# A change to a kernel

A Trainium2 kernel in Tile. Each change is traced through the code before it is run; then its result is given, and at the end why.

## The inputs

The reference program's inputs, by name, type and shape:

~~~text
x: float32 [6250, 256]
src: int32 [200000]
dst: int32 [200000]
edge_attr_128: float32 [200000, 128]
L0_gnn_W_edge: float32 [128, 256]
L0_gnn_b_edge: float32 [256]
L0_gnn_W1: float32 [256, 256]
L0_gnn_b1: float32 [256]
L0_gnn_W2: float32 [256, 256]
L0_gnn_b2: float32 [256]
L0_gnn_eps: float32 []
L0_gnn_gamma: float32 [256]
L0_gnn_beta: float32 [256]
L1_gnn_W: float32 [4, 256, 64]
L1_gnn_att: float32 [4, 128]
~~~

## The kernel

This version passes the check below. Parts that the changes do not touch are left out, as marked.

~~~python
from contextlib import ExitStack
import concourse.bass as bass
import concourse.tile as tile
from concourse import mybir
F32 = mybir.dt.float32
F32R = mybir.dt.float32r
BF16 = mybir.dt.bfloat16
I32 = mybir.dt.int32
AF = mybir.ActivationFunctionType
OP = mybir.AluOpType
AX = mybir.AxisListType
ET = mybir.EngineType
ds = bass.ds
PSUM = bass.MemoryType.PSUM
DRAM = bass.MemoryType.DRAM
P = 128
S = 14
D = 256
H = 4
F = 64
ZW = H * (F + 1)
ZR = ZW + H
WX = D + 2 * H + 1
EW = 3 * H // 2 + 1
LN_EPS = 1e-5
BN_EPS = 1e-5
SLOPE = 0.01
NEG = -1000.0
BIG = 1e30
XB_FROM = 8
TB = 4
LEAD = 2
LOOK = 3
RING = 5
YB = 8
SHORT = 7
XTB = 4
FIRST = 384
CH = 512
IN_RANGE = "the value is an id of a node, which the kinds of inputs bound"
def dram_view(ap, offset, dims):
    return bass.AP(tensor=ap.tensor, offset=ap.offset + offset, ap=dims)
def group_starts(nsub):
    return list(range(0, nsub, S)) + [nsub]
def gnn(ctx, tc, io, N, E):
    nc = tc.nc
    NSUB = -(-E // P)
    gs = group_starts(NSUB)
    G = len(gs) - 1
    KT = max(1, sum(t >= NSUB - 24 for t in gs[1:-1]))
    GU = NSUB // S
    GB = min(XB_FROM, G)
    NB = -(-N // P)
    NW = (NB + 1) * P
    SP_ = S * P
    def groups(g):
        return range(gs[g], gs[g + 1])
    def rows(t):
        return min(P, E - t * P)
    const = ctx.enter_context(tc.tile_pool(name="const", bufs=1))
    dram = ctx.enter_context(tc.tile_pool(name="dram", bufs=1, space=DRAM))
    z_tab = dram.tile([N, ZR], F32, name="z_tab")
    ed_tab = dram.tile([NW, EW], F32, name="ed_tab")
    xb_tab = dram.tile([N, D], F32, name="xb_tab")
    hT_tab = dram.tile([D, NW], F32, name="hT_tab")
    pen_tab = dram.tile([G, 3 * (P + 1)], F32, name="pen_tab")
    dl_tab = dram.tile([NSUB, P], BF16, name="dl_tab")
    nc.scalar.preload_act_table_set("natural_log_exp_and_others")
    src_sb = const.tile([P, NSUB], I32, name="src_sb")
    n0 = gs[1]
    nc.sync.dma_start(src_sb[:, :n0], io["src_p"][:, :n0])
    we_sb = const.tile([P, D], F32, name="we_sb")
    nc.scalar.dma_start(we_sb, io["W_edge"])
    be_bc = const.tile([P, D], F32, name="be_bc")
    nc.scalar.dma_start(be_bc, io["b_edge"].rearrange("o d -> (o d)").partition_broadcast(P))
    gf_i = const.tile([P, 2 * G], I32, name="gf_i")
    nc.scalar.dma_start(gf_i, io["gfl"].partition_broadcast(P))
    consts = const.tile([P, 2 * P + 1], F32, name="consts")
# ... lines 79 to 82 left out
    bias3 = const.tile([3, 2, D], BF16, name="bias3")
    def bias_rows(row):
        be3 = row[:1, :3 * D // 2].bitcast(BF16).rearrange("p (c d) -> p c d", c=3)
        br = row[:1, 2 * D:3 * D]
        nc.vector.tensor_copy(be3[:, 0], be_bc[:1])
        nc.vector.tensor_sub(br, be_bc[:1], be3[:, 0])
        nc.vector.tensor_copy(be3[:, 1], br)
        nc.vector.tensor_sub(be3[:, 2], br, be3[:, 1])
        for c in range(3):
            for i in range(2):
                nc.scalar.dma_start(bias3[c:c + 1, i], be3[:, c])
    nil = const.tile([P, 1, 1], F32, name="nil")
    nc.vector.memset(nil, 0.0)
    ones3 = const.tile([3, P], BF16, name="ones3")
    nc.vector.memset(ones3, 1.0)
    gf = const.tile([P, 2 * G], F32, name="gf")
    nc.vector.tensor_copy(gf, gf_i)
    first, last = gf[:, :G], gf[:, G:]
    dloc = const.tile([P, NSUB], F32, name="dloc")
    pen_f = const.tile([P, NSUB + 1], F32, name="pen_f")
    RG = 10
# ... lines 104 to 106 left out
    vio = const.tile([P, 2 * len(parts) + 8], F32, name="vio")
    nc.vector.memset(vio, 0.0)
    def minus_first(out, dst_i, firsts):
        k = firsts.shape[1]
        w = dst_i.shape[1]
        nc.vector.tensor_tensor(out.rearrange("p (g s) -> p g s", g=k), dst_i.rearrange("p (g s) -> p g s", g=k),
                                firsts.unsqueeze(2).to_broadcast([P, k, w // k]), op=OP.subtract)
    def positions(r, pool):
        c0, c1, firsts = parts[r]
        dst_i = pool.tile([P, RG * S], I32, tag="dst_i", name="dst_i")[:, :c1 - c0]
        nc.sync.dma_start(dst_i, io["dst_p"][:, c0:c1])
        yield
        yield
        minus_first(dloc[:, c0:c1], dst_i, firsts)
    def order(r, pool):
        c0, c1, _ = parts[r]
        dst_i = pool.tile([P, RG * S], I32, tag="dst_i", name="dst_i2")[:, :c1 - c0]
        nc.sync.dma_start(dst_i, io["dst_p"][:, c0:c1])
        dnx_i = pool.tile([P, RG * S], I32, tag="dnx_i", name="dnx_i")[:, :c1 - c0]
# ... lines 126 to 128 left out
        lf = pool.tile([P, RG * S], F32, tag="lf", name="lf")[:, :c1 - c0]
# ... lines 130 to 133 left out
    w1_sb = const.tile([P, 2, D], F32, name="w1_sb")
    w2_sb = const.tile([P, 2, D], F32, name="w2_sb")
    cols = const.tile([P, 4, 2], F32, name="cols")
    b1_c, b2_c, ga_c, bt_c = (cols[:, i, :] for i in range(4))
    ope = const.tile([P, 1], F32, name="ope")
    eps_c = const.tile([P, 1], F32, name="eps_c")
    fpart = const.tile([P, G], F32, name="fpart")
    eqn = const.tile([P, G], F32, name="eqn")
    ohlast = const.tile([P, G], F32, name="ohlast")
    negs = const.tile([P, 1], F32, name="negs")
    gout = const.tile([1, G], I32, name="gout")
    oidx = const.tile([P, KT], I32, name="oidx")
    trips = const.tile([1, 1], I32, name="trips")
    nbs = const.tile([P, G], F32, name="nbs")
    rnb = const.tile([P, G], F32, name="rnb")
    keep0 = const.tile([P, G], F32, name="keep0")
    whole0 = const.tile([P, G], F32, name="whole0")
    span_i = const.tile([1, G], I32, name="span_i")
    opem = const.tile([P, G], F32, name="opem")
    g_sum = const.tile([P, 2, G], F32, name="g_sum")
    g_mean = const.tile([P, 2, G], F32, name="g_mean")
    g_sq = const.tile([P, 2, G], F32, name="g_sq")
    wc = const.tile([P, 2, WX], F32, name="wc")
    def load_rest():
        if G > 1:
            nc.sync.dma_start(src_sb[:, n0:], io["src_p"][:, n0:])
        nc.scalar.dma_start(w1_sb, io["W1"].rearrange("(k p) f -> p k f", p=P))
        nc.scalar.dma_start(w2_sb, io["W2"].rearrange("(k p) f -> p k f", p=P))
        nc.scalar.dma_start(cols, io["cols"].rearrange("p (a c) -> p a c", c=2))
        nc.scalar.dma_start(ope, io["eps"].partition_broadcast(P))
# ... lines 164 to 187 left out
    def tables(psum, wk):
# ... lines 189 to 192 left out
        dg = wk.tile([P, G], F32, tag="hw", name="dg")
# ... lines 194 to 203 left out
        vsum = wk.tile([P, 1], F32, tag="vsum", name="vsum")
        nc.vector.tensor_reduce(vsum, vio, axis=AX.X, op=OP.add)
        nc.sync.dma_start(wc[:, :, :D], io["W_h"].rearrange("(k p) f -> p k f", p=P))
        att = wk.tile([P, 2, D], F32, tag="tt", name="att", bufs=1)
# ... lines 208 to 210 left out
        ws = wk.tile([P, D], F32, tag="ag", name="ws")
# ... lines 212 to 217 left out
        ones_m = wk.tile([P, P], F32, tag="mk", name="ones_m")
        nc.vector.memset(ones_m, 1.0 / D)
        nc.vector.memset(wc[:, :, WX - 1:], 1.0 / D)
        pm = psum.tile([P, WX - 1], F32, tag="pt", name="pm")
# ... lines 222 to 226 left out
        pv = psum.tile([1, 1], F32, tag="pt", name="pv")
        nc.tensor.matmul(pv, vsum, ones_m[:, :1], start=True, stop=True)
        yield
        tf = wk.tile([1, 1], F32, tag="vsum", name="tf")
        nc.vector.tensor_scalar(tf, pv, 0.0, None, op0=OP.is_gt)
        nc.vector.tensor_copy(trips, tf)
    def break_columns():
        h = NSUB // 2
        for c0, c1 in ((1, h), (h, NSUB)):
            nc.vector.tensor_tensor(pen_f[:, c0:c1], dloc[:, c0:c1], dloc[:, c0 - 1:c1 - 1], op=OP.not_equal)
            nc.vector.tensor_scalar(pen_f[:, c0:c1], pen_f[:, c0:c1], -BIG, None, op0=OP.mult)
            yield
        nc.vector.memset(pen_f[:, :GU * S].rearrange("p (g s) -> p g s", s=S)[:, :, 0], -BIG)
        for g in range(GU, G):
            nc.vector.memset(pen_f[:, gs[g]:gs[g] + 1], -BIG)
        nc.vector.memset(pen_f[:, NSUB:], -BIG)
    def break_rows(psum, wk):
        gi = wk.tile([P, 2], I32, tag="gi", name="gi", bufs=1)
# ... lines 245 to 248 left out
        fl = wk.tile([P, 2, G], F32, tag="fl", name="fl", bufs=1)
# ... lines 250 to 255 left out
        pr = psum.tile([P, 2, P], F32, tag="pt", name="pr")
# ... lines 257 to 259 left out
        gf2 = wk.tile([P, 2], F32, tag="gf2", name="gf2", bufs=1)
        nc.vector.tensor_copy(gf2, gi)
        fx = wk.tile([P, P + 1], F32, tag="fx", name="fx", bufs=1)
        lx = wk.tile([P, P + 1], F32, tag="lx", name="lx", bufs=1)
# ... lines 264 to 268 left out
        pen = wk.tile([P, 3, P + 1], F32, tag="pen", name="pen", bufs=1)
# ... lines 270 to 275 left out
    def place_rows(t0, psum, wk):
        w = min(P, NSUB - t0)
        pr = psum.tile([P, P], F32, tag="pt", name="pr2")
        nc.tensor.transpose(pr[:w], dloc[:, t0:t0 + w], ident)
        yield
        yield
        pb = wk.tile([P, P], BF16, tag="pb", name="pb")
        nc.scalar.copy(pb[:w], pr[:w])
        nc.sync.dma_start(dl_tab[t0:t0 + w], pb[:w])
    def rsqrt_steps(out, var, tmp):
        nc.scalar.activation(out, var, AF.Ln, bias=eps_c)
        nc.scalar.activation(out, out, AF.Exp, scale=-0.5)
        yield
        nc.vector.tensor_mul(tmp, out, out)
        yield
        nc.vector.scalar_tensor_tensor(tmp, var, LN_EPS, tmp, op0=OP.add, op1=OP.mult)
        yield
        nc.vector.tensor_scalar(tmp, tmp, -0.5, 1.5, op0=OP.mult, op1=OP.add)
        yield
        nc.vector.tensor_mul(out, out, tmp)
    def weave(*steps):
        todo = list(steps)
        while todo:
            todo = [s_ for s_ in todo if next(s_, True) is None]
    def rsqrt(*args):
        weave(rsqrt_steps(*args))
    def split3(out, v, pool):
        r = pool.tile(list(v.shape), F32, tag="split", name="split_r")
        nc.vector.tensor_copy(out[..., 0], v)
        nc.vector.tensor_sub(r, v, out[..., 0])
        nc.vector.tensor_copy(out[..., 1], r)
        nc.vector.tensor_sub(out[..., 2], r, out[..., 1])
    def rows_of(hw, psum, tag):
        p = psum.tile([P, D], F32, tag=tag, name="rows")
        for k in range(2):
            nc.tensor.transpose(p[:, k * P:(k + 1) * P], hw[:, k], ident)
        return p
    def finish(o, ag, h, rstd, pool):
        for _ in finish_steps(o, ag, h, rstd, pool):
            pass
    def finish_steps(o, ag, h, rstd, pool):
        den = ag[:, :, F]
        rd = pool.tile([P, H], F32, tag="rd", name="rd")
# ... lines 319 to 321 left out
        t = pool.tile([P, D], F32, tag="fin", name="fin")
# ... lines 323 to 326 left out
        s6 = pool.tile([P, 6], F32, tag="s6", name="s6")
        mv = pool.tile([P, 2], F32, tag="fmv", name="fmv")
        nc.vector.bn_stats(s6, t)
        nc.vector.bn_aggr(mv, s6)
        rs = pool.tile([P, 2], F32, tag="frs", name="frs")
# ... lines 332 to 338 left out
    tab = stage.enter_context(tc.tile_pool(name="tab", bufs=1))
    h2T = tab.tile([P, 2, NW], F32, name="h2T")
    eap = stage.enter_context(tc.tile_pool(name="eap", bufs=3))
# ... lines 342 to 345 left out
    stat = stage.enter_context(tc.tile_pool(name="stat", bufs=1))
    def mlp(hw, h2_dst, pool, pps, parts_=(None,), room=None):
        w = len(parts_) * P
        p1 = pps.tile([P, 2, w], F32, tag="pt", name="p1")
        r1 = pool.tile([P, 2, w], F32, tag="r1", name="r1", bufs=1)
# ... lines 351 to 360 left out
        p2 = pps.tile([P, 2, w], F32, tag="pt", name="p2")
# ... lines 362 to 373 left out
    def part_stats(g, pool):
        def part(p2):
            mk = pool.tile([P, P], F32, tag="mk", name="mk")
            nc.vector.tensor_scalar(mk, iota_r, nbs[:, g:g + 1], None, op0=OP.is_lt)
            pm = pool.tile([P, 2, P], F32, tag="pmk", name="pmk")
            for m in range(2):
                nc.vector.scalar_tensor_tensor(pm[:, m], p2[:, m], 1.0, mk, op0=OP.mult, op1=OP.mult,
                                               accum_out=g_sum[:, m, g:g + 1])
            nc.vector.tensor_scalar(g_mean[:, :, g], g_sum[:, :, g], rnb[:, g:g + 1], None, op0=OP.mult)
            for m in range(2):
                nc.vector.scalar_tensor_tensor(pm[:, m], mk, g_mean[:, m, g:g + 1], pm[:, m],
                                               op0=OP.mult, op1=OP.subtract)
                nc.scalar.activation(pm[:, m], pm[:, m], AF.Square, accum_out=g_sq[:, m, g:g + 1])
        return part
    def edge_messages(early, width, src_cols, ea, pool, gp, pe):
        xg = gp.tile([P, 2, D], F32, tag="xg", name="xg")
# ... lines 390 to 393 left out
        pt = pe.tile([P, 2, D], F32, tag="pe", name="pt")
# ... lines 395 to 398 left out
        tt = pool.tile([P, 2, D], F32, tag="tt", name="tt")
        nc.vector.tensor_add(tt[:, :width], pt[:, :width], xg[:, :width])
        return tt
    SG = max(0, G - 8)
    SE = G - SG + (SG > 0)
    ST = {}
    def merge(*args):
        for _ in merge_steps(*args):
            pass
# ... lines 408 to 421 left out
    def stats_early(pool, wk):
        for k, w in (("es", SE), ("em", SE), ("eq", SE), ("dif", SE)):
            ST[k] = pool.tile([P, 2, w], F32, name="st_" + k)
        en = ST["en"] = pool.tile([P, SE], F32, name="st_en")
        yield
        if SG > 0:
            rn = pool.tile([P, 1], F32, name="st_rn")
# ... lines 429 to 432 left out
            yield from merge_steps(ST["em"][:, :, 0], ST["eq"][:, :, 0], g_sum[:, :, :SG], g_mean[:, :, :SG], g_sq[:, :, :SG],
                  nbs[:, :SG], rn, wk.tile([P, D], F32, tag="dif", name="dif", bufs=1)[:, :2 * SG].rearrange("p (m g) -> p m g", m=2))
            nc.vector.tensor_scalar(ST["es"][:, :, 0], ST["em"][:, :, 0], en[:, :1], None, op0=OP.mult)
        nc.vector.tensor_copy(en[:, SE - G + SG:], nbs[:, SG:])
    def stats_of_groups(mv, mp):
        mean, var = mv[:, :, 0], mv[:, :, 1]
        for o, i in ((ST["es"], g_sum), (ST["em"], g_mean), (ST["eq"], g_sq)):
            nc.vector.tensor_copy(o[:, :, SE - G + SG:], i[:, :, SG:])
        merge(mean, var, ST["es"], ST["em"], ST["eq"], ST["en"], 1.0 / N, ST["dif"])
        nc.vector.tensor_scalar(var, var, 1.0 / N, 0.0, op0=OP.mult, op1=OP.max)
        nc.vector.tensor_add(mean, mean, b2_c)
    AHEAD = []
    with ExitStack() as st:
        gp = st.enter_context(tc.tile_pool(name="gp", bufs=11))
        ldp = st.enter_context(tc.tile_pool(name="ldp", bufs=1))
        wk = st.enter_context(tc.tile_pool(name="wk", bufs=2))
        hlp = st.enter_context(tc.tile_pool(name="hlp", bufs=6))
        ohp = st.enter_context(tc.tile_pool(name="ohp", bufs=3))
        pe = st.enter_context(tc.tile_pool(name="pe", bufs=4, space=PSUM))
        pg = st.enter_context(tc.tile_pool(name="pg", bufs=3, space=PSUM))
        pps = st.enter_context(tc.tile_pool(name="pps", bufs=1, space=PSUM))
        carried = [None]
        wide = pen_f.shape[1] >= TB * D
        def totals(g, acc, xw, hw):
            ag = wk.tile([P, D], F32, tag="ag", name="ag")
# ... lines 458 to 469 left out
            if g + 1 < G:
                end = nc.values_load(span_i[:1, g:g + 1], engines=[ET.DVE], min_val=0, max_val=P - 1,
                                     skip_runtime_bounds_check_because="the value is clamped")
                new = wk.tile([P, 2], F32, tag="carry", name="carry")
# ... lines 474 to 478 left out
        HW = {}
        room = [0, False]
        def flush(g, acc, xw):
            two = G - G % 2 - 2
            if g < two and g % 2 == 0:
                HW[g + 1] = wk.tile([P, 2, 2 * P], F32, tag="hw", name="hw")
# ... lines 485 to 487 left out
            if hw is None:
                hw = wk.tile([P, 2, P], F32, tag="hw", name="hw1")
# ... lines 490 to 498 left out
        def window(g):
            base = nc.values_load(gf_i[:1, g:g + 1], engines=[ET.SP], min_val=0,
                                  max_val=N - 1, skip_runtime_bounds_check_because=IN_RANGE)
            xw = wk.tile([P, D], F32, tag="xw", name="xw", bufs=3)
            nc.sync.dma_start(xw, io["x"][ds(base, P)])
            return xw
        def first_table():
# ... lines 506 to 511 left out
            for i in range(len(todo) + LEAD):
                if i < len(todo):
# ... lines 514 to 516 left out
                    else:
                        xr = gp.tile([P, TB, D], F32, tag="xr", name="xr", bufs=LEAD + (not wide))
# ... lines 519 to 527 left out
        def pieces(g):
            t0, t1 = gs[g], gs[g + 1]
            ea_t = eap.tile([P, SP_], F32, tag="ea", name="ea_t")
            cuts = [0, 2, 8, t1 - t0] if g == 0 else [0, t1 - t0]
            for c0, c1 in zip(cuts, cuts[1:]):
                if c1 > c0:
                    nc.sync.dma_start(ea_t[:, c0 * P:c1 * P], io["eaT"][:, (t0 + c0) * P:(t0 + c1) * P])
            for t in range(t0, t1):
                EA[t] = ea_t[:, (t - t0) * P:(t - t0 + 1) * P]
        def ahead():
            c0 = AHEAD[-1][1] if AHEAD else 0
            c1 = max([c for c in cuts if c0 <= c <= c0 + SP_ // 2], default=c0)
            if c1 > c0:
                xa = eap.tile([P, SP_], F32, tag="ea", name="ea_x")
                xa = xa[:, :2 * (c1 - c0)].rearrange("p (k n) -> p k n", k=2)
                nc.sync.dma_start(xa, io["xT"].rearrange("(k p) n -> p k n", p=P)[:, :, c0:c1])
                AHEAD.append((c0, c1, xa))
        def hot(g):
            n = gs[g + 1] - gs[g]
            oh = OH[g] = ohp.tile([P, S, P], F32R, tag="oh", name="oh")
# ... lines 548 to 560 left out
        def zeros():
            for c0 in range(0, NW, 640):
                nc.scalar.copy(h2T[:, :, c0:min(c0 + 640, NW)], nil.to_broadcast([P, 2, min(640, NW - c0)]))
                yield
        pairs_ = [(g, j0, min(2, gs[g + 1] - gs[g] - j0)) for g in range(G) for j0 in range(0, gs[g + 1] - gs[g], 2)]
        EA, OH, ACC, XW = {}, {}, {}, {}
        early = stats_early(stat, wk)
        PT, XG, HL = {}, {}, {}
        def fetch(k):
            g, j0, w = pairs_[k]
            XG[k] = gp.tile([P, 2, D], F32, tag="xg", name="xg")
            for i in range(w):
                t = gs[g] + j0 + i
                nc.gpsimd.indirect_dma_start(
                    out=XG[k][:, i, :], out_offset=None, in_=io["x"] if g < GB else xb_tab,
                    in_offset=bass.IndirectOffsetOnAxis(ap=src_sb[:, t:t + 1], axis=0))
        def features(k):
            g, j0, w = pairs_[k]
            pt = PT[k] = pe.tile([P, 2, D], F32, tag="pe", name="pt")
            if g < GB:
                nc.tensor.matmul(pt[:, :w], ones3, bias3[:, :w], start=True, stop=False)
            for i in range(w):
                nc.tensor.matmul(pt[:, i, :], EA.pop(gs[g] + j0 + i), we_sb, start=not g < GB, stop=(not g < GB or i == w - 1))
        def sums(k):
            g, j0, w = pairs_[k]
            nc.vector.tensor_add(PT[k][:, :w], PT[k][:, :w], XG.pop(k)[:, :w])
        def upper(k):
            g, j0, w = pairs_[k]
            HL[k] = hlp.tile([P, 2, 2, D], F32R, tag="hl", name="hl")
            nc.scalar.activation(HL[k][:, :w, 0], PT[k][:, :w], AF.Relu)
        def lower(k):
            g, j0, w = pairs_[k]
            nc.vector.scalar_tensor_tensor(HL[k][:, :w, 1], PT.pop(k)[:, :w], 0.0, HL[k][:, :w, 0].bitcast(F32),
                                           op0=OP.max, op1=OP.subtract)
        def add_up(k):
            g, j0, w = pairs_[k]
            n = gs[g + 1] - gs[g]
            if j0 == 0:
                ACC[g] = pg.tile([P, 2, D], F32, tag="acc", name="acc")
            hl = HL.pop(k)
            for i in range(w):
                nc.tensor.matmul(ACC[g].rearrange("p a d -> p (a d)"), OH[g][:, j0 + i],
                                 hl[:, i].rearrange("p a d -> p (a d)"), start=(j0 + i == 0), stop=(j0 + i == n - 1))
        K = len(pairs_)
        firsts_ = [k for k in range(K) if pairs_[k][1] == 0]
        lasts_ = [k for k in range(K) if k + 1 == K or pairs_[k + 1][1] == 0]
        TG = max(0, min(G - 3, GB + len(parts) + 2))
        with tc.manual_schedule(engines={ET.DVE, ET.PE, ET.Activation, ET.SP}):
            def run(gen):
                for _ in gen:
                    pass
            run(positions(0, ldp))
            pieces(0)
            bias_rows(gp.tile([P, TB * D], F32, tag="xr", name="row", bufs=LEAD + (not wide)))
# ... lines 615 to 627 left out
            def step(queue):
                while queue:
                    if next(queue[0], True) is None:
                        return True
                    queue.pop(0)
                return False
            def drive(k, hurry):
                for a in list(active):
                    if k >= a[0] and (a[2] > 0 or active[0] is a):
                        a[2] = next(a[1], 0)
                        if hurry and a[2] > 0 and k < K:
                            a[2] = next(a[1], 0)
                        if a[2] == 0:
                            active.remove(a)
                        else:
                            a[0] = k + (1 if hurry else abs(a[2]))
                            if a[2] < 0:
                                a[2] = -1
# ... lines 646 to 719 left out
    def middle(h2T, stats, ahead=()):
        with ExitStack() as st:
            mp = st.enter_context(tc.tile_pool(name="mp", bufs=1))
            BB = CH // P
            yp = st.enter_context(tc.tile_pool(name="yp", bufs=2))
            zp = st.enter_context(tc.tile_pool(name="zp", bufs=1))
            sm = st.enter_context(tc.tile_pool(name="sm", bufs=3))
            pz = st.enter_context(tc.tile_pool(name="pz", bufs=4, space=PSUM))
            hT = hT_tab.rearrange("(k p) n -> p k n", p=P)
            mv = mp.tile([P, 2, 2], F32, name="mv")
            mean, var = mv[:, :, 0], mv[:, :, 1]
            rs = mp.tile([P, 2], F32, name="rs")
            tmp = mp.tile([P, 2], F32, name="tmp")
            sc = mp.tile([P, 2], F32, name="sc")
            sh = mp.tile([P, 2], F32, name="sh")
            zero = zp.tile([P, 2, P], F32, name="zero")
            e_all = zp.tile([P, NB, H], F32, name="e_all")
            r_all = zp.tile([P, NB], F32, name="r_all")
            zts = [zp.tile([P, BB, ZR], F32, name=f"zt{i}") for i in range(3)]
            M = {}
            late = [ci for ci, (c0, c1) in enumerate(cs) if not any(a0 <= c0 and c1 <= a1 for a0, a1, _ in ahead)]
            def load(ci):
                c0, c1 = cs[ci]
                xt = yp.tile([P, 2, CH], F32, tag="xt", name="xt", bufs=XTB)
                nc.sync.dma_start(xt[:, :, :c1 - c0], io["xT"].rearrange("(k p) n -> p k n", p=P)[:, :, c0:c1])
                M["xt", ci] = xt[:, :, :c1 - c0]
# ... lines 746 to 749 left out
            def relus(ci, k):
                c0, c1 = cs[ci]
                if k == 0:
                    M["hn", ci] = yp.tile([P, 2, CH], F32, tag="hn", name="hn", bufs=5)
                nc.scalar.activation(M["hn", ci][:, k, :c1 - c0], h2T[:, k, c0:c1], AF.Relu,
                                     bias=sh[:, k:k + 1], scale=sc[:, k:k + 1])
            def add_x(ci):
                c0, c1 = cs[ci]
                hn = M["hn", ci][:, :, :c1 - c0]
                nc.vector.tensor_tensor(hn, hn, M.pop(("xt", ci)), op=OP.add)
                nc.sync.dma_start(hT[:, :, c0:c1], hn)
            def square(ci, k):
                c0, c1 = cs[ci]
                w = c1 - c0
                hn = M["hn", ci]
                if k == 1:
                    M["sq", ci] = yp.tile([P, 2, CH], F32, tag="sq", name="sq")
                    nc.vector.tensor_mul(M["sq", ci][:, 1, :w], hn[:, 1, :w], hn[:, 1, :w])
                else:
                    nc.scalar.activation(M["sq", ci][:, 0, :w], hn[:, 0, :w], AF.Square)
            def add_sq(ci):
                c0, c1 = cs[ci]
                sq = M["sq", ci][:, :, :c1 - c0]
                nc.vector.tensor_add(sq[:, 0], sq[:, 0], sq[:, 1])
            def products(ci):
# ... lines 775 to 777 left out
                for b in range((c1 - c0) // P):
                    if b % 2 == 0:
                        qs.append(pz.tile([P, 2, 4 * P], F32, tag="pz", name="q"))
# ... lines 781 to 786 left out
            def tables_out(ci):
# ... lines 788 to 791 left out
                mm = sm.tile([P, BB, 2], F32, tag="mm", name="mm")
                for q, j, n in two:
                    nc.vector.tensor_copy(mm[:, j:j + n], q[:, :n, WX - 1:WX + 1])
                var = sm.tile([P, BB], F32, tag="var", name="var")
                tm = sm.tile([P, BB], F32, tag="tm", name="tm")
# ... lines 797 to 805 left out
                for q, j, n in two:
# ... lines 807 to 810 left out
                    for b in range(n):
                        nc.scalar.activation(zt[:, j + b, :ZW].rearrange("p (h f) -> p h f", f=F + 1)[:, :, :F],
                                             q[:, b, :D].rearrange("p (h f) -> p h f", f=F), AF.Copy,
                                             scale=rr[:, j + b:j + b + 1])
# ... lines 815 to 819 left out
            def dst_table(b0, b1):
                e7 = zp.tile([P, b1 - b0, EW], F32, name=f"e7_{b0}")
                nc.vector.tensor_copy(e7[:, :, EW - 1], r_all[:, b0:b1])
                split3(e7.bitcast(BF16)[:, :, :3 * H].rearrange("p b (h c) -> p b h c", c=3), e_all[:, b0:b1], zp)
                nc.sync.dma_start(ed_tab[b0 * P:b1 * P].rearrange("(b p) d -> p b d", p=P), e7)
            nch = len(cs)
            half = nch // 2
            def at(f, i, *args):
                if 0 <= i < nch:
                    f(i, *args)
            with tc.manual_schedule(engines={ET.DVE, ET.PE, ET.Activation, ET.SP}):
# ... lines 831 to 838 left out
                for zt in zts:
                    nc.vector.memset(zt[:, :, :ZW].rearrange("p b (h f) -> p b h f", f=F + 1)[:, :, :, F:], 1.0)
                nc.sync.dma_start(hT[:, :, NB * P:], zero)
                nc.sync.dma_start(ed_tab[NB * P:], zero[:, 0, :EW])
                todo = late[XTB:]
                for i in range(nch + 3):
# ... lines 845 to 855 left out
                    if i >= 3:
                        at(add_x, i)
                        at(add_sq, i - 1)
                    if i in late and todo:
                        load(todo.pop(0))
                    if i - 3 == half:
                        dst_table(0, cs[half][1] // P)
                dst_table(cs[half][1] // P, NB)
    rest_ = ExitStack()
    rest_.enter_context(tc.manual_schedule(engines={ET.DVE, ET.PE, ET.Activation, ET.SP}))
    middle(h2T, stats_of_groups, AHEAD)
    stage.close()
    with ExitStack() as st:
        one = st.enter_context(tc.tile_pool(name="one2", bufs=1))
        ring = one.tile([P, RING * S, ZR], F32, name="ring")
        ohp = st.enter_context(tc.tile_pool(name="ohp2", bufs=2))
        wk = st.enter_context(tc.tile_pool(name="wk2", bufs=3))
        yp = st.enter_context(tc.tile_pool(name="yp2", bufs=YB))
        ps = st.enter_context(tc.tile_pool(name="ps2", bufs=1, space=PSUM))
        pa = st.enter_context(tc.tile_pool(name="pa2", bufs=2, space=PSUM))
        exs = ps.tile([P, 2, S * H], F32, name="exs")
        pds = [ps.tile([P, S, H, 3], F32, name=f"pds{i}") for i in range(2)]
        trbk = ps.tile([P, 2 * P + 4 * H], F32, name="trbk")
        niota = one.tile([P, 1], F32, name="niota")
        nc.vector.tensor_scalar(niota, iota_c, -1.0, None, op0=OP.mult)
        downs, ups = [], []
        for i in range(3):
            d_ = one.tile([H, P + 1], F32, name=f"down{i}")
            u_ = one.tile([H, P + 1], F32, name=f"up{i}")
            nc.vector.memset(d_, -BIG)
            nc.vector.memset(u_, -BIG)
            downs.append(d_)
            ups.append(u_)
        T = {"slot": 0}
        def size(g):
            return gs[g + 1] - gs[g]
        def by_edge(v, g):
            return v[:, :H * size(g)].rearrange("p (h s) -> p s h", h=H)
        def by_head(v, g):
            return v[:, :H * size(g)].rearrange("p (h s) -> p h s", h=H)
        def gather(g):
            n = size(g)
            slot = T["slot"] if T["slot"] + n <= RING * S else 0
            T["slot"] = slot + n
            zg = ring[:, slot:slot + n]
            for j, t in enumerate(groups(g)):
                nc.gpsimd.indirect_dma_start(
                    out=zg[:, j, :], out_offset=None, in_=z_tab,
                    in_offset=bass.IndirectOffsetOnAxis(ap=src_sb[:, t:t + 1], axis=0))
            T["zg", g] = zg
        def loads(g):
            n = size(g)
            base = nc.values_load(gf_i[:1, g:g + 1], engines=[ET.SP], min_val=0, max_val=N - 1,
                                  skip_runtime_bounds_check_because=IN_RANGE)
            dlb = ohp.tile([P, SP_], BF16, tag="dlb", name="dlb")
            nc.sync.dma_start(dlb[:, :n * P], dram_view(dl_tab, gs[g] * P, [[0, P], [1, n * P]]))
            edw = wk.tile([P, EW], F32, tag="edw", name="edw", bufs=9)
            nc.sync.dma_start(edw, ed_tab[ds(base, P)])
            T["dlb", g], T["edw", g] = dlb, edw
        def load_pen(g):
            pen = wk.tile([H, 3, P + 1], F32, tag="pen", name="pen")
            nc.sync.dma_start(pen.rearrange("h a p -> h (a p)"),
                              dram_view(pen_tab, g * 3 * (P + 1), [[0, H], [1, 3 * (P + 1)]]))
            T["pen", g] = pen
        def load_h(g):
            base = nc.values_load(gf_i[:1, g:g + 1], engines=[ET.SP], min_val=0, max_val=N - 1,
                                  skip_runtime_bounds_check_because=IN_RANGE)
            hw = wk.tile([P, 2, P], F32, tag="hw", name="hw2")
            nc.sync.dma_start(hw, hT_tab.rearrange("(k p) n -> p k n", p=P)[:, :, ds(base, P)])
            T["hw", g] = hw
        def places(g):
            n = size(g)
            ohT = ohp.tile([P, SP_], BF16, tag="ohT", name="ohT", bufs=3)
            nc.scalar.activation(ohT[:, :n * P], T.pop(("dlb", g))[:, :n * P], AF.Square, bias=niota)
            T["ohT", g] = ohT
            yield
            nc.scalar.activation(ohT[:, :n * P], ohT[:, :n * P], AF.Relu, bias=1.0, scale=-2.0)
        def breaks(g):
            n = size(g)
            brk = wk.tile([P, S * H + 1], F32, tag="brk", name="brk", bufs=5)
            nc.scalar.copy(by_head(brk, g), pen_f[:, gs[g]:gs[g + 1]].unsqueeze(1).to_broadcast([P, H, n]))
            nc.scalar.copy(brk[:, H * n:H * n + 1], negs)
            T["brk", g] = brk
        def dst_parts(g):
            n = size(g)
            pd = T["pd", g] = pds[g % 2]
            ohT = T.pop(("ohT", g))
            for j in range(n):
                if j and j % 2 == 0:
                    yield
                nc.tensor.matmul(pd[:, j].rearrange("p h c -> p (h c)"), ohT[:, j * P:(j + 1) * P],
                                 T["edw", g].bitcast(BF16)[:, :3 * H], start=True, stop=True)
        def onehots(g):
            n = size(g)
            oh = T["oh", g] = ohp.tile([P, S, P], F32, tag="oh", name="oh", bufs=3)
            for i in range(n):
                nc.scalar.activation(oh[:, i], iota_r, AF.Square, bias=dloc[:, gs[g] + i:gs[g] + i + 1], scale=-1.0)
                if i % 4 == 3:
                    yield
            h = (n + 1) // 2
            for c0, c1 in ((0, h), (h, n)):
                if c1 > c0:
                    nc.scalar.activation(oh[:, c0:c1], oh[:, c0:c1], AF.Relu, bias=1.0, scale=-2.0)
                yield
        def scan_on(out, v, g):
            n = H * size(g)
            nc.vector.tensor_tensor_scan(out[:, :n], T["brk", g][:, :n], v[:, :n], -BIG, op0=OP.add, op1=OP.max)
        def scan_back(out, v, g):
            n = H * size(g)
            nc.vector.tensor_tensor_scan(out[:, :n][:, ::-1], T["brk", g][:, 1:n + 1][:, ::-1], v[:, :n][:, ::-1],
                                         -BIG, op0=OP.add, op1=OP.max)
        def logits(g):
            n = H * size(g)
            e = wk.tile([P, S * H], F32, tag="e", name="e")
            v = wk.tile([P, S * H], F32, tag="v", name="v")
            nc.vector.tensor_reduce(by_edge(e, g), T.pop(("pd", g))[:, :size(g)], axis=AX.X, op=OP.add)
            nc.vector.tensor_add(by_edge(e, g), by_edge(e, g), T["zg", g][:, :, ZW:])
            nc.vector.scalar_tensor_tensor(e[:, :n], e[:, :n], SLOPE, e[:, :n], op0=OP.mult, op1=OP.max)
            nc.vector.tensor_scalar(v[:, :n], e[:, :n], 0.0, NEG, op0=OP.is_equal, op1=OP.mult)
            nc.vector.tensor_add(v[:, :n], v[:, :n], e[:, :n])
            run = wk.tile([P, S * H], F32, tag="run", name="run")
            scan_on(run, v, g)
            top = wk.tile([P, S * H], F32, tag="top", name="top")
# ... lines 979 to 983 left out
        def rows_between(g):
            pen, tr = T.pop(("pen", g)), T.pop(("tr", g))
            down, up = downs[g % 3], ups[g % 3]
            nc.vector.tensor_tensor_scan(down[:, 1:], pen[:, 1, :P], tr[:, 0], down[:, :1], op0=OP.add, op1=OP.max)
            nc.vector.tensor_tensor_scan(up[:, :P][:, ::-1], pen[:, 2, :P][:, ::-1], tr[:, 1][:, ::-1], -BIG,
                                         op0=OP.add, op1=OP.max)
            both = wk.tile([H, 2, P], F32, tag="both", name="both")
# ... lines 991 to 999 left out
        def maxima(g):
            n, w = H * size(g), size(g)
            top, bk, v = T.pop(("top", g)), T.pop(("bk", g)), T.pop(("v", g))
            ends = by_head(top, g)[:, :, 0:w:w - 1]
            nc.vector.tensor_tensor(ends, ends, bk.rearrange("p c h -> p h c"), op=OP.max)
            run = wk.tile([P, S * H], F32, tag="run2", name="run2")
            scan_on(run, top, g)
            m = wk.tile([P, S * H], F32, tag="m", name="m")
# ... lines 1008 to 1012 left out
            if g > 0:
                dm = wk.tile([1, H], F32, tag="dm", name="dm")
                nc.vector.tensor_tensor(dm, bk[:1, 0], by_head(m, g)[:1, :, 0], op=OP.subtract)
                nc.scalar.activation(dm, dm, AF.Exp)
                T["dm", g] = dm
            T.pop(("brk", g))
        def weigh(g, j0, w):
            n = size(g)
            if j0 == 0:
                T["acc", g] = pa.tile([P, H, F + 1], F32, tag="acc", name="acc2")
            y = yp.tile([P, 2, H, F + 1], F32, tag="y", name="y")
            nc.vector.tensor_tensor(
                y[:, :w], T["zg", g][:, j0:j0 + w, :ZW].rearrange("p s (h f) -> p s h f", f=F + 1),
                by_edge(T["ex", g], g)[:, j0:j0 + w].unsqueeze(3).to_broadcast([P, w, H, F + 1]), op=OP.mult)
            for i in range(w):
                nc.tensor.matmul(T["acc", g].rearrange("p h f -> p (h f)"), T["oh", g][:, j0 + i, :],
                                 y[:, i].rearrange("p h f -> p (h f)"), start=(j0 + i == 0), stop=(j0 + i == n - 1))
        def leave(g):
            acc = T["acc", g]
            px = rows_of(T.pop(("hw", g)), ps, "px")
            if g > 0:
                pcs = wk.tile([1, ZW], F32, tag="pcs", name="pcs")
                nc.scalar.copy(pcs, T.pop(("pc", g - 1)))
            yield
            if g + 1 < G:
                ag = wk.tile([P, H, F + 1], F32, tag="ag2", name="ag2", bufs=2)
                nc.scalar.copy(ag, acc)
            yield
            if g > 0:
                cr = wk.tile([1, H, F + 1], F32, tag="cr", name="cr")
                if g > 1:
                    nc.vector.scalar_tensor_tensor(pcs, T.pop(("cr", g - 1)).rearrange("p h f -> p (h f)"),
                                                   whole0[:1, g - 1:g], pcs, op0=OP.mult, op1=OP.add)
                nc.vector.tensor_tensor(cr, pcs.rearrange("p (h f) -> p h f", f=F + 1),
                                        T.pop(("dm", g)).unsqueeze(2).to_broadcast([1, H, F + 1]), op=OP.mult)
                nc.vector.tensor_add(acc[:1], acc[:1], cr)
                T["cr", g] = cr
            o = wk.tile([P, D], F32, tag="o", name="o")
            steps = finish_steps(o, T.pop(("acc", g)), px, T.pop(("edw", g))[:, EW - 1:], wk)
            next(steps)
            yield
            if g + 1 < G:
                pc = T["pc", g] = ps.tile([1, ZW], F32, tag="pc", name="pc")
                nc.tensor.matmul(pc, ohlast[:, g:g + 1], ag.rearrange("p h f -> p (h f)"), start=True, stop=True)
            next(steps)
            yield
            for _ in steps:
                pass
            if g + KT < G:
                obase = nc.values_load(gout[:1, g:g + 1], engines=[ET.SP], min_val=0, max_val=N - P,
                                       skip_runtime_bounds_check_because="the value is a minimum with the bound")
                nc.sync.dma_start(io["out"][ds(obase, P)], o)
            else:
                nc.gpsimd.indirect_dma_start(
                    out=io["out"], out_offset=bass.IndirectOffsetOnAxis(ap=oidx[:, g - G + KT:g - G + KT + 1], axis=0), in_=o, in_offset=None,
                    bounds_check=N - 1, oob_is_err=False)
        def pairs(g):
            n = size(g)
            return [(j, min(2, n - j)) for j in range(0, n, 2)]
        turn = max(0, G - SHORT)
        def among(gg):
            return [g for g in gg if 0 <= g < G]
        def summed(i):
            return among([i - 2] if i <= turn else [i - 2, i - 1] if i == turn + 1 else [i - 1])
        def run(gen):
            for _ in gen:
                pass
        def step(queue):
            while queue:
                if next(queue[0], True) is None:
                    return
                queue.pop(0)
        with tc.manual_schedule(engines={ET.DVE, ET.PE, ET.Activation, ET.SP}):
            gather(0)
# ... lines 1087 to 1094 left out
            out = []
            for i in range(G + 2):
                work = summed(i)
                units = [(g, *u) for g in work for u in pairs(g)]
                hots = [onehots(g) for g in summed(i + 1)]
                outs = [leave(g) for g in summed(i - 1) if ("acc", g) in T]
                parts_, spots = iter(()), []
# ... lines 1102 to 1106 left out
                if i < G:
                    load_pen(i)
                for g in work:
                    load_h(g)
                    maxima(g)
                if i + 2 < G:
                    parts_ = dst_parts(i + 2)
                def some(k, parts=True):
                    for _ in range(min(k, len(units))):
                        weigh(*units.pop(0))
                        if parts:
                            next(parts_, None)
                if i == G - 1 and i > turn + 1:
                    some(2)
                    logits(i)
                    step(outs)
                    step(hots)
                    some(2)
                    step(hots)
                    rows_between(i)
                    step(outs)
                    some(1)
                    step(hots)
                    step(outs)
                    while units or hots:
                        some(1)
                        step(hots)
                    step(outs)
                    out = outs
                    continue
                while out:
                    step(out)
                if i + 1 < G:
                    breaks(i + 1)
                step(outs)
                for g in among([i - 1] if i <= turn else []):
                    rows_between(g)
                step(spots)
# ... lines 1145 to 1150 left out
                some(1)
                step(outs)
                step(hots)
                some(1)
                step(hots)
                for g in among([i] if i >= turn else []):
                    rows_between(g)
                step(outs)
                some(1)
                step(hots)
                step(outs)
                some(1)
                step(hots)
                some(1)
                while outs:
                    step(outs)
                while units or hots:
                    some(1)
                    step(hots)
                    if len(work) > 1 and not out and len(units) < 4 and ("acc", work[0]) in T:
                        out = [leave(work[0])]
                    step(out)
                for _ in parts_:
                    pass
    rest_.close()
    def blocks(body):
        with ExitStack() as st:
            one = st.enter_context(tc.tile_pool(name="slow", bufs=1))
            lo_f = one.tile([P, 1], F32, name="lo_f")
            lo_i = one.tile([P, 1], I32, name="lo_i")
            b_f = one.tile([P, 1], F32, name="b_f")
# ... lines 1182 to 1189 left out
    def edge_columns(t, lo_f, pool):
        sc_ = pool.tile([P, 1], I32, tag="s_src", name="s_src")
        dc_ = pool.tile([P, 1], I32, tag="s_dst", name="s_dst")
        nc.sync.dma_start(sc_, io["src_p"][:, ds(t, 1)])
        nc.sync.dma_start(dc_, io["dst_p"][:, ds(t, 1)])
        dl = pool.tile([P, 1], F32, tag="s_dl", name="s_dl")
        nc.vector.tensor_copy(dl, dc_)
        nc.vector.tensor_sub(dl, dl, lo_f)
        oh = pool.tile([P, P], F32, tag="s_oh", name="s_oh")
        nc.vector.tensor_scalar(oh, iota_r, dl, None, op0=OP.is_equal)
        return sc_, oh
    def slow_first(h2T, lo_f, base):
        with ExitStack() as st:
            pool = st.enter_context(tc.tile_pool(name="sl0", bufs=1))
            pps = st.enter_context(tc.tile_pool(name="sl0p", bufs=1, space=PSUM))
            tot = pool.tile([P, D], F32, name="tot")
            nc.vector.memset(tot, 0.0)
            with tc.For_i(0, NSUB, 1) as t:
                sc_, oh = edge_columns(t, lo_f, pool)
                ea1 = pool.tile([P, P], F32, name="ea1")
# ... lines 1210 to 1212 left out
                acc = pps.tile([P, D], F32, name="s_acc")
                nc.tensor.matmul(acc, oh, tt[:, 0], start=True, stop=True)
                nc.vector.tensor_add(tot, tot, acc)
            xw = pool.tile([P, 2, P], F32, name="xw")
            nc.sync.dma_start(xw, io["xT"].rearrange("(k p) n -> p k n", p=P)[:, :, ds(base, P)])
            pT = pps.tile([P, 2, P], F32, tag="pt", name="s_pT")
            for k in range(2):
                nc.tensor.transpose(pT[:, k, :], tot[:, k * P:(k + 1) * P], ident)
            hw = pool.tile([P, 2, P], F32, name="s_hw")
            nc.vector.scalar_tensor_tensor(hw, xw, ope, pT, op0=OP.mult, op1=OP.add)
            for _ in mlp(hw, lambda m, i: h2T[:, m, ds(base, P)], pool, pps):
                pass
    def slow_second(lo_f, base):
        with ExitStack() as st:
            pool = st.enter_context(tc.tile_pool(name="sl1", bufs=1))
            pps = st.enter_context(tc.tile_pool(name="sl1p", bufs=1, space=PSUM))
            fp = pool.tile([P, 1], F32, name="s_fp")
            nc.vector.tensor_add(fp, iota_c, lo_f)
            e7w = pool.tile([P, EW], F32, name="s_edw")
            nc.sync.dma_start(e7w, ed_tab[ds(base, P)])
            edw = e7w.bitcast(BF16)[:, :3 * H]
            hw = pool.tile([P, 2, P], F32, name="s_hw2")
            nc.sync.dma_start(hw, hT_tab.rearrange("(k p) n -> p k n", p=P)[:, :, ds(base, P)])
            sel = pool.tile([H, H, P], F32, name="s_sel")
            nc.vector.tensor_copy(sel, ident[:H, :H].unsqueeze(2).to_broadcast([H, H, P]))
            mw = pool.tile([P, H], F32, name="s_mw")
            nc.vector.memset(mw, -BIG)
            tot = pool.tile([P, H, F + 1], F32, name="s_tot")
            nc.vector.memset(tot, 0.0)
            m3 = pool.tile([P, H, 3], BF16, name="s_m3")
            def logits(t):
                sc_, oh = edge_columns(t, lo_f, pool)
                zg = pool.tile([P, ZR], F32, tag="s_zg", name="s_zg")
                nc.gpsimd.indirect_dma_start(out=zg, out_offset=None, in_=z_tab,
                                             in_offset=bass.IndirectOffsetOnAxis(ap=sc_, axis=0))
                dbc = pool.tile([P, P], I32, tag="s_dbc", name="s_dbc")
                nc.sync.dma_start(dbc, io["dst_row"][ds(t * P, P)].partition_broadcast(P))
                ohT = pool.tile([P, P], BF16, tag="s_ohT", name="s_ohT")
                nc.vector.tensor_scalar(ohT, dbc, fp, None, op0=OP.is_equal)
                pd = pps.tile([P, H, 3], F32, tag="s_pd", name="s_pd")
                nc.tensor.matmul(pd.rearrange("p h c -> p (h c)"), ohT, edw, start=True, stop=True)
                e = pool.tile([P, H], F32, tag="s_e", name="s_e")
                v = pool.tile([P, H], F32, tag="s_v", name="s_v")
# ... lines 1256 to 1261 left out
            with tc.For_i(0, NSUB, 1) as t:
                zg, oh, ohT, v = logits(t)
                pv = pps.tile([H, P], F32, tag="s_pv", name="s_pv")
                nc.tensor.transpose(pv, v, ident)
                vT = pool.tile([H, P], F32, name="s_vT")
                nc.scalar.copy(vT, pv)
                pen = pool.tile([P, P], F32, name="s_pen")
                nc.vector.tensor_scalar(pen, ohT, -1.0, BIG, op0=OP.add, op1=OP.mult)
                pb = pps.tile([P, H, P], F32, name="s_pb")
                for h in range(H):
                    nc.tensor.matmul(pb[:, h, :], sel[:, h, :], vT, start=True, stop=True)
                u = pool.tile([P, H, P], F32, name="s_u")
                nc.vector.tensor_tensor(u, pb, pen.unsqueeze(1).to_broadcast([P, H, P]), op=OP.add)
                mx = pool.tile([P, H], F32, name="s_mx")
# ... lines 1276 to 1278 left out
            with tc.For_i(0, NSUB, 1) as t:
                zg, oh, ohT, v = logits(t)
                pd = pps.tile([P, H, 3], F32, tag="s_pd", name="s_pdm")
                nc.tensor.matmul(pd.rearrange("p h c -> p (h c)"), ohT, m3.rearrange("p h c -> p (h c)"),
                                 start=True, stop=True)
                md = pool.tile([P, H], F32, name="s_md")
# ... lines 1285 to 1288 left out
                y = pool.tile([P, H, F + 1], F32, name="s_y")
                nc.vector.tensor_tensor(y, zg[:, :ZW].rearrange("p (h f) -> p h f", f=F + 1),
                                        v.unsqueeze(2).to_broadcast([P, H, F + 1]), op=OP.mult)
                acc = pps.tile([P, ZW], F32, name="s_acc1")
                nc.tensor.matmul(acc, oh, y.rearrange("p h f -> p (h f)"), start=True, stop=True)
                nc.vector.tensor_add(tot, tot, acc.rearrange("p (h f) -> p h f", f=F + 1))
            o = pool.tile([P, D], F32, name="s_o")
            finish(o, tot, rows_of(hw, pps, "s_px"), e7w[:, EW - 1:], pool)
            nc.sync.dma_start(io["out"][ds(base, P)], o)
    def stats_of_all(h2T):
        def stats(mv, mp):
            cuts = [(c, min(c + 512, N)) for c in range(0, N, 512)]
            st6 = mp.tile([P, 2, len(cuts), 6], F32, name="st6")
            for k in range(2):
                for i, (c0, c1) in enumerate(cuts):
                    nc.vector.bn_stats(st6[:, k, i, :], h2T[:, k, c0:c1])
                nc.vector.bn_aggr(mv[:, k, :], st6[:, k].rearrange("p a b -> p (a b)"))
        return stats
    redo = nc.values_load(trips, min_val=0, max_val=1, skip_runtime_bounds_check_because="it is 0 or 1")
    with tc.For_i(0, redo, 1):
        with tc.tile_pool(name="tab_s", bufs=1) as ts_:
            h2s = ts_.tile([P, 2, NW], F32, name="h2s")
# ... lines 1311 to 1316 left out
def kernel(**inputs):
# ... lines 1318 to 1322 left out
    N, E = x.shape[0], src.shape[0]
    NSUB = -(-E // P)
    starts = group_starts(NSUB)
    EP = NSUB * P
    NW = (-(-N // P) + 1) * P
    def padded(v, n, fill):
        return np.concatenate([v, np.full((n - v.shape[0],), fill, v.dtype)])
    def by_part(v):
        return np.concatenate([v[a * P:b * P].reshape(P, b - a) for a, b in zip(starts, starts[1:])], axis=1)
    def columns(v):
        return v.reshape(2, P).T
# ... lines 1334 to 1364 left out
    io = {k[3:]: nc.dram_tensor(k, v.shape, mybir.dt.from_np(v.dtype), kind="ExternalInput").ap()
          for k, v in arrays.items()}
    io["out"] = nc.dram_tensor("out", (N, D), F32, kind="ExternalOutput").ap()
    for k, s in kernel.debug.items():
        io[k] = nc.dram_tensor("out_" + k, s, F32, kind="ExternalOutput").ap()
# ... lines 1370 to 1373 left out
kernel.debug = {}
~~~

## The check

Each version is built for the chip and then run in the instruction-level simulator with its race detector on. The run must end, and the outputs must be finite and agree with the reference within bounds. A version can fail by a data race, a semaphore race, a deadlock, NaN or inf, wrong values, a read of memory that it has not written, or a refusal by the build. The simulator fills memory that was never written with NaN and refuses most reads of bytes that still belong to an earlier tile. Tile gives a tile its slot at its first write; tiles of one tag take their slots in the order in which the code first writes them, while other ready work may be reordered; a deadlock over slots is found when the kernel is built.

## Change 1, to the kernel above

~~~diff
--- before.py
+++ after.py
@@ -33,7 +33,7 @@
 LOOK = 3
 RING = 5
 YB = 8
-SHORT = 7
+SHORT = 9
 XTB = 4
 FIRST = 384
 CH = 512
@@ -872,9 +872,10 @@
         wk = st.enter_context(tc.tile_pool(name="wk2", bufs=3))
         yp = st.enter_context(tc.tile_pool(name="yp2", bufs=YB))
         ps = st.enter_context(tc.tile_pool(name="ps2", bufs=1, space=PSUM))
-        pa = st.enter_context(tc.tile_pool(name="pa2", bufs=2, space=PSUM))
+        pa = st.enter_context(tc.tile_pool(name="pa2", bufs=3, space=PSUM))
         exs = ps.tile([P, 2, S * H], F32, name="exs")
-        pds = [ps.tile([P, S, H, 3], F32, name=f"pds{i}") for i in range(2)]
+        pds_ = [ps.tile([P, S * H * 3 + ZW], F32, name=f"pds{i}") for i in range(2)]
+        pds = [p_[:, :S * H * 3].rearrange("p (s h c) -> p s h c", h=H, c=3) for p_ in pds_]
         trbk = ps.tile([P, 2 * P + 4 * H], F32, name="trbk")
         niota = one.tile([P, 1], F32, name="niota")
         nc.vector.tensor_scalar(niota, iota_c, -1.0, None, op0=OP.mult)
@@ -909,7 +910,7 @@
                                   skip_runtime_bounds_check_because=IN_RANGE)
             dlb = ohp.tile([P, SP_], BF16, tag="dlb", name="dlb")
             nc.sync.dma_start(dlb[:, :n * P], dram_view(dl_tab, gs[g] * P, [[0, P], [1, n * P]]))
-            edw = wk.tile([P, EW], F32, tag="edw", name="edw", bufs=9)
+            edw = wk.tile([P, EW], F32, tag="edw", name="edw", bufs=11)
             nc.sync.dma_start(edw, ed_tab[ds(base, P)])
             T["dlb", g], T["edw", g] = dlb, edw
         def load_pen(g):
@@ -920,7 +921,7 @@
         def load_h(g):
             base = nc.values_load(gf_i[:1, g:g + 1], engines=[ET.SP], min_val=0, max_val=N - 1,
                                   skip_runtime_bounds_check_because=IN_RANGE)
-            hw = wk.tile([P, 2, P], F32, tag="hw", name="hw2")
+            hw = wk.tile([P, 2, P], F32, tag="hw", name="hw2", bufs=5)
             nc.sync.dma_start(hw, hT_tab.rearrange("(k p) n -> p k n", p=P)[:, :, ds(base, P)])
             T["hw", g] = hw
         def places(g):
@@ -1011,7 +1012,7 @@
             nc.scalar.activation(ex[:, :n], v[:, :n], AF.Exp)
             T["ex", g] = ex
             if g > 0:
-                dm = wk.tile([1, H], F32, tag="dm", name="dm")
+                dm = wk.tile([1, H], F32, tag="dm", name="dm", bufs=6)
                 nc.vector.tensor_tensor(dm, bk[:1, 0], by_head(m, g)[:1, :, 0], op=OP.subtract)
                 nc.scalar.activation(dm, dm, AF.Exp)
                 T["dm", g] = dm
@@ -1052,7 +1053,7 @@
             next(steps)
             yield
             if g + 1 < G:
-                pc = T["pc", g] = ps.tile([1, ZW], F32, tag="pc", name="pc")
+                pc = T["pc", g] = pds_[g % 2][:1, S * H * 3:]
                 nc.tensor.matmul(pc, ohlast[:, g:g + 1], ag.rearrange("p h f -> p (h f)"), start=True, stop=True)
             next(steps)
             yield
@@ -1092,12 +1093,15 @@
             for g in among([2]):
                 run(places(g))
             breaks(0)
-            out = []
+            out, waiting = [], []
             for i in range(G + 2):
                 work = summed(i)
                 units = [(g, *u) for g in work for u in pairs(g)]
                 hots = [onehots(g) for g in summed(i + 1)]
-                outs = [leave(g) for g in summed(i - 1) if ("acc", g) in T]
+                outs = []
+                while waiting and (i > turn or len(waiting) > 1):
+                    outs.append(leave(waiting.pop(0)))
+                waiting += work
                 parts_, spots = iter(()), []
                 if i + 1 < G:
                     gather(i + 1)
@@ -1167,7 +1171,8 @@
                 while units or hots:
                     some(1)
                     step(hots)
-                    if len(work) > 1 and not out and len(units) < 4 and ("acc", work[0]) in T:
+                    if len(work) > 1 and not out and len(units) < 4 and work[0] in waiting:
+                        waiting.remove(work[0])
                         out = [leave(work[0])]
                     step(out)
                 for _ in parts_:
~~~

### Trace

1. The hunks, in order.
- `SHORT` 7 to 9: `turn = max(0, G - SHORT)` moves two groups earlier.
- `pa` bufs 2 to 3: tag `acc`, one more PSUM bank.
- `pds` become views of two tiles `pds_` of `S*H*3 + ZW` = 168 + 260 = 428 fp32.
- `edw` bufs 9 to 11, `hw` 3 to 5, `dm` 3 to 6: SBUF slots in `wk2`.
- `pc` is no longer a tile of tag `pc`; it is `pds_[g % 2][:1, 168:]`.
- `waiting` list: `leave(g)` starts one iteration later while `i <= turn`.
- The `len(work) > 1` test uses `waiting` instead of `("acc", work[0]) in T`.

2. PSUM banks. Before: `exs` (448 B), `pds0`, `pds1`, `trbk` (1088 B), `px` (1024 B), `pc`, two `acc` (1040 B each) = 8 banks. After: `pc` goes and a third `acc` comes, 8 again. Each `pds_` is 1712 B, under 2048, so the `pc` output at bytes 672 to 1712 stays in one bank, starting at partition 0. This fits.

3. SBUF growth per partition: `hw` 2 × 1024 B, `edw` 2 × 32 B, `dm` 3 × 32 B, about 2.2 KiB. The total cannot be formed from the printed lines.

4. New schedule. `summed(i)` is [i-2] for `i <= turn`, [turn-1, turn] at turn+1, then [i-1].
- i=2: waiting empty, then [0].
- i=3: length 1, nothing popped; waiting [0,1].
- i=4: pops 0; waiting [1,2].
- Middle: iteration i runs `leave(i-4)` and weighs i-2.
- i=turn: pops turn-4; waiting [turn-3, turn-2].
- i=turn+1: both pop into `outs`; waiting [turn-1, turn]; later `out = [leave(turn-1)]`.
- i=turn+2: `out` drained, `outs = [leave(turn)]`.
- Afterwards `leave(i-2)`; i=G+1 leaves G-1.

Every group leaves once and in ascending order. For `turn` of 0 or 1 every pop happens at `i > turn`, as before.

5. `acc` slots. At middle iteration i, acc i-4 (leaving), i-3 (waiting) and i-2 (being weighed) are live: three, matching `bufs=3`. At turn+1 four appear: turn-3, turn-2, turn-1, turn. Is acc(turn) first written before acc(turn-3) is released in the traced order? With a full group turn-1 there are 7 units, and `weigh(turn, 0)` is the eighth. The printed lines hold five `some(1)` before `while outs: step(outs)`. Lines 1145 to 1150 are left out. `leave(turn-3)` is first in `outs` and gets the early `step(outs)` calls. The old code had `outs = [leave(turn-2)]`, whose slot acc(turn) took under bufs=2, so the wait has the same place in the order. No cycle shows in the printed lines.

6. Other slots. `hw`: `load_h(i-2)` runs before the leave; i-4, i-3, i-2 are live, and turn-3..turn (four) at turn+1, within 5. `dm`: written in `maxima`, popped in `leave`, four live at most, within 6. `edw` lives one iteration longer and gains two slots. `ring`, `oh` and `ex` are read only by `logits`, `maxima` and `weigh` in the printed lines, so the later leave does not hold them.

7. Is `pc(g)` read before it is overwritten? It is written in `leave(g)` and read by `nc.scalar.copy(pcs, T.pop(("pc", g - 1)))` in the first segment of `leave(g+1)`. The next write of those bytes is `pc(g+2)` in `leave(g+2)`. Leaves run one after another: `step` works on `queue[0]` only, `while outs` precedes the creation of `out`, and `while out: step(out)` precedes `step(outs)`. In the `i == G - 1` branch `step(outs)` comes without draining `out`, but `out` from turn+1 was drained at turn+2, since G-1 = turn+8. The dictionary key exists at each pop and the bytes are intact.

8. Do `dst_parts` writes spoil `pc`? They write `pd[:, j]`, columns 12j to 12j+12, all below 168, with `start=True, stop=True`. The Trainium skill, page "PSUM — Partial Sum Buffer", states that a first matmul clears the written-bits of the bank on the quadrants it touches but leaves the data, which stays readable by VectorE and ScalarE. `pc` keeps its values. In the other direction the `pc` matmul clears bits in quadrant 0 over the `pd` columns; each `pd` matmul is a complete group that overwrites, so nothing accumulates on a cleared bit. `logits` reads `pd[:, :size(g)]` only, never the `pc` columns.

9. Bank sharing between engines. The same page warns that two engines on one bank and quadrant collide even on disjoint columns. New pairs in bank `pds_[p]`: the PE write of `pc` against the VectorE `tensor_reduce` of `pd`, the ScalarE read of `pc` against PE writes of `pd`, and the ScalarE read against the VectorE read. All lie within one tile, `pds_[p]`, where Tile serialises same-bank accesses of two engines. The views are slices of that tile: `p_[:, :S * H * 3]` and `pds_[g % 2][:1, S * H * 3:]`. These pairs are ordered.

10. PE against PE. The `pc` matmul has K=128 (`ohlast[:, g:g + 1]`, `ag`) and the `pd` matmuls have K=128 (`ohT`, `edw`): one row tile. The Trainium skill, page "TensorE: Matmul & The Clock Gate", states that matmuls start and end in program order. The collision case of different row tiles is not met.

11. Can the added bank edges form a cycle? Each edge runs from an earlier traced access to a later one, and `manual_schedule` names DVE, PE, Activation and SP. Middle trip i: `leave(i-4)` reads pc(i-5) in bank (i-1)%2 and writes pc(i-4) in bank i%2, where `dst_parts(i+2)` also writes. The read of pd(i) in `logits(i)` is in omitted lines, but `T.pop(("pd", g))` and the parity are unchanged. The edges add stalls, not cycles. The `pds_` tiles have distinct names in a bufs=1 pool and never rotate.

12. Output stores. `nc.sync.dma_start(io["out"][ds(obase, P)], o)` is still issued in ascending g. Its neighbours on SP shift by an iteration, while `o` rotates in three slots as before. At turn+1 two leaves write `o` in turn, each slot waiting on an earlier store. `cr` (3 slots), `pcs`, `ag2` (2 slots) and `px` (1 slot) are consumed within one or two consecutive leaves.

13. Weighing. No printed line gives a certain fault. The riskiest new access is the ScalarE read of `pc` in a bank that PE and VectorE use for `pd`; it is closed by `pds_[g % 2][:1, S * H * 3:]` being part of one tile and by `start=True, stop=True` on every matmul there. The open risks rank as follows: a slot deadlock at turn+1 through omitted lines or the earlier `turn`, then SBUF space. The forecast is a pass.

Verdict before the run: it passes the check (chance of passing: 69 in 100).

### Result

The version passed the check.

## Why change 1 passed

A near version deadlocked:

~~~text
DeadlockException: Deadlock detected!
Tile dm_40281 (needed by I-40282, InstTensorTensor from kernel.py::1016) is waiting for a slot of tag 'dm' (without tag= or offset=, a tile's tag is its name) of pool 'wk2' (bufs=3); all of that tag's slots are held by dm_39861, dm_40051, dm_40266.
If the tiles on a line above must be live at the same time, raise bufs= for their tag or give some of them another tag.
  line 1375, in kernel: with tile.TileContext(nc) as tc, ExitStack() as ctx:
~~~

From that version to this one:

~~~diff
--- before.py
+++ after.py
@@ -911,5 +911,5 @@
             dlb = ohp.tile([P, SP_], BF16, tag="dlb", name="dlb")
             nc.sync.dma_start(dlb[:, :n * P], dram_view(dl_tab, gs[g] * P, [[0, P], [1, n * P]]))
-            edw = wk.tile([P, EW], F32, tag="edw", name="edw", bufs=9)
+            edw = wk.tile([P, EW], F32, tag="edw", name="edw", bufs=11)
             nc.sync.dma_start(edw, ed_tab[ds(base, P)])
             T["dlb", g], T["edw", g] = dlb, edw
@@ -922,5 +922,5 @@
             base = nc.values_load(gf_i[:1, g:g + 1], engines=[ET.SP], min_val=0, max_val=N - 1,
                                   skip_runtime_bounds_check_because=IN_RANGE)
-            hw = wk.tile([P, 2, P], F32, tag="hw", name="hw2")
+            hw = wk.tile([P, 2, P], F32, tag="hw", name="hw2", bufs=5)
             nc.sync.dma_start(hw, hT_tab.rearrange("(k p) n -> p k n", p=P)[:, :, ds(base, P)])
             T["hw", g] = hw
@@ -1013,5 +1013,5 @@
             T["ex", g] = ex
             if g > 0:
-                dm = wk.tile([1, H], F32, tag="dm", name="dm")
+                dm = wk.tile([1, H], F32, tag="dm", name="dm", bufs=6)
                 nc.vector.tensor_tensor(dm, bk[:1, 0], by_head(m, g)[:1, :, 0], op=OP.subtract)
                 nc.scalar.activation(dm, dm, AF.Exp)
@@ -1054,5 +1054,5 @@
             yield
             if g + 1 < G:
-                pc = T["pc", g] = pds_[(g + 1) % 2][:1, S * H * 3:]
+                pc = T["pc", g] = pds_[g % 2][:1, S * H * 3:]
                 nc.tensor.matmul(pc, ohlast[:, g:g + 1], ag.rearrange("p h f -> p (h f)"), start=True, stop=True)
             next(steps)
~~~

The place that stopped the near version is tag `dm`, and the count below puts it at `i == turn + 1`. The delayed `leave` keeps the `dm` of each group up to turn-3 one iteration longer, from `maxima(g)` to `T.pop(("dm", g))` in `leave(g)`. In a middle trip three are live: i-4, i-3 and i-2. At turn+1, `outs` holds `leave(turn-3)` and `leave(turn-2)`, both unstarted. `for g in work:` then runs `maxima` for turn-1 and turn before the first `step(outs)`, so four `dm` tiles are live. `bufs=6` covers them.

The near version left `dm` at the pool's `bufs=3`. Its message shows dm_40281 waiting while dm_39861, dm_40051 and dm_40266 hold all slots, likely turn-3, turn-2 and turn-1. The read that frees the oldest, `nc.vector.tensor_tensor(cr, ...)` in `leave`, is traced later on DVE than the waiting subtraction, and `manual_schedule` names DVE. The message does not name that read, so the pair is likely. The deadlock was found at build, so no program resulted.

The rule comes from the message: tiles of one tag that are live together need that many slots. The count of four comes from the code. The original kernel had only `leave(turn-2)` pending there, so three were live and three slots sufficed.

`pc` shares a bank with `pd` safely because every matmul there has `start=True, stop=True` and both are views of one tile, in which Tile orders two engines' accesses to a bank. The Trainium skill's PSUM page says a first matmul clears bits, not data. The chip was not run.

The trace in hindsight. Step 6 decided it: "four live at most, within 6" is the count that three slots missed. Step 13 ranked the `pc` read as the riskiest access, while the near version failed on `dm` slots.

One clause in step 6 is false: `oh` "read only by `logits`, `maxima` and `weigh`". `onehots` also reads `oh`, in its in-place Relu, which does not affect the outcome.

Step 5 (`acc` at turn+1) and step 11 (where `logits(i)` is called) rested on left-out lines. Step 11 wrongly places the read of `pd(i)` itself in omitted lines: the `tensor_reduce` in `logits` is printed, and only the call in a middle trip is left out. Step 6 gave `edw` no count. The pass settles the slot deadlock at turn+1, the earlier `turn` and SBUF space for the shapes checked.

To carry over. When a change delays a consumer stage in a hand-ordered pipeline, recount the live tiles of every tag that stage releases, at the trip where two groups are produced at once. Compare that count with `bufs`, including small tags that use the pool default.
